# Per-expert weight loads spread over the context pass, with their own semaphores, and an earlier start for each dense set's multiply

A Trainium2 kernel in raw Bass, reviewed for correctness before it was run.

## The reference

~~~python
import numpy as np
import jax
import jax.numpy as jnp
def _softmax(x, axis=-1):
    return jax.nn.softmax(x, axis=axis)
def _gelu(x):
    return jax.nn.gelu(x, approximate=True)
def _silu(x):
    return jax.nn.silu(x)
def _sigmoid(x):
    return jax.nn.sigmoid(x)
def _layernorm(x, axis=-1, eps=1e-05):
    m = jnp.mean(x, axis=axis, keepdims=True)
    v = jnp.var(x, axis=axis, keepdims=True)
    return (x - m) / jnp.sqrt(v + eps)
def _scatter_add(tgt, idx, src, axis=0):
    return tgt.at[idx].add(src)
def _segment_sum(src, seg, n):
    return jax.ops.segment_sum(src, seg, n)
kernel_name = 'mk_gps_d1_gnn_r8_e4079a'
def setup_inputs(seed: int=0):
    np.random.seed(seed)
    _w = jnp.asarray
    def _rec_inputs():
        import jax
        import jax.numpy as jnp
        _gk = jax.random.key(seed)
        x = -0.0003713 + 1 * jax.random.normal(jax.random.fold_in(_gk, 1), (6250, 256), jnp.float32)
        src = jax.random.randint(jax.random.fold_in(_gk, 2), (200000,), 0, 6250, jnp.int32)
        dst = jax.random.randint(jax.random.fold_in(_gk, 3), (200000,), 0, 6250, jnp.int32)
        _o = jnp.argsort(dst, stable=True)
        src = src[_o]
        dst = dst[_o]
        return (x, src, dst)
    x, src, dst = _rec_inputs()
    def _L0_gnn_setup():
        import jax, jax.numpy as jnp
        import numpy as np
        N_NODES = 6250
        EPS = 1e-12
        key = jax.random.key(seed)
        k1, k2, k3 = jax.random.split(key, 3)
        d_in, d_out, n_edges = (256, 256, 100000)
        input_matrix = jax.random.normal(k1, (N_NODES, d_in), dtype=jnp.float32)
        adjacency_coo_matrix = jax.random.randint(k2, (2, n_edges), 0, N_NODES, dtype=jnp.int64)
        W = jax.random.normal(k3, (2 * d_in, d_out), dtype=jnp.float32) * (1.0 / np.sqrt(2 * d_in))
        b = jnp.zeros((d_out,), dtype=jnp.float32)
        return {'input_matrix': input_matrix, 'adjacency_coo_matrix': adjacency_coo_matrix, 'W': W, 'b': b}
    _L0_gnn_all = _L0_gnn_setup()
    _L0_gnn_in = {k: v for k, v in _L0_gnn_all.items() if k in ('W', 'b')}
    del _L0_gnn_all
    def _L0_mix_setup():
        import jax, jax.numpy as jnp
        import numpy as np
        HEADS = 8
        DIM_HEAD = 32
        SCALE = DIM_HEAD ** (-0.5)
        EPS = 1e-05
        def _layernorm_gamma(x, gamma):
            mu = jnp.mean(x, axis=-1, keepdims=True)
            var = jnp.var(x, axis=-1, keepdims=True)
            return (x - mu) * jax.lax.rsqrt(var + EPS) * gamma
        key = jax.random.key(seed)
        k1, k2, k3 = jax.random.split(key, 3)
        B, N, D = (8, 2048, 256)
        hidden = HEADS * DIM_HEAD
        x = jax.random.normal(k1, (B, N, D), dtype=jnp.float32)
        Wqkv = jax.random.normal(k2, (D, 3 * hidden), dtype=jnp.float32) * D ** (-0.5)
        Wout = jax.random.normal(k3, (hidden, D), dtype=jnp.float32) * hidden ** (-0.5)
        gamma = jnp.ones((D,), dtype=jnp.float32)
        return {'x': x, 'Wqkv': Wqkv, 'Wout': Wout, 'gamma': gamma}
    _L0_mix_all = _L0_mix_setup()
    _L0_mix_in = {k: v for k, v in _L0_mix_all.items() if k in ('Wqkv', 'Wout', 'gamma')}
    del _L0_mix_all
    def _L0_ffn_setup():
        import jax, jax.numpy as jnp
        import numpy as np
        NUM_EXPERTS = 8
        TOP_K = 2
        B, S, D = (8, 1024, 256)
        def _moe(tokens, router_w, w1, b1, w2, b2):
            N = tokens.shape[0]
            E = router_w.shape[0]
            logits = tokens.astype(jnp.float32) @ router_w.astype(jnp.float32).T
            probs = jax.nn.softmax(logits, axis=-1)
            rw, re = jax.lax.top_k(probs, TOP_K)
            if TOP_K > 1:
                rw = rw / jnp.maximum(rw.sum(-1, keepdims=True), 1e-12)
            rw = rw.astype(tokens.dtype)
            combine = jnp.zeros((N, E), tokens.dtype).at[jnp.arange(N)[:, None], re].set(rw)
            out = tokens
            for e in range(E):
                h = jax.nn.gelu(tokens @ w1[e] + b1[e], approximate=False)
                y = h @ w2[e] + b2[e]
                out = out + combine[:, e:e + 1] * y
            return out
        key = jax.random.key(seed)
        ks = jax.random.split(key, 4)
        scale = 1.0 / np.sqrt(D).astype(np.float32)
        return {'input_embeddings': jax.random.normal(ks[0], (B, S, D), jnp.float32), 'router_w': jax.random.normal(ks[1], (NUM_EXPERTS, D), jnp.float32) * scale, 'w1': jax.random.normal(ks[2], (NUM_EXPERTS, D, D), jnp.float32) * scale, 'b1': jnp.zeros((NUM_EXPERTS, D), jnp.float32), 'w2': jax.random.normal(ks[3], (NUM_EXPERTS, D, D), jnp.float32) * scale, 'b2': jnp.zeros((NUM_EXPERTS, D), jnp.float32)}
    _L0_ffn_all = _L0_ffn_setup()
    _L0_ffn_in = {k: v for k, v in _L0_ffn_all.items() if k in ('router_w', 'w1', 'b1', 'w2', 'b2')}
    del _L0_ffn_all
    return {'x': x, 'src': src, 'dst': dst, 'L0_gnn_W': _L0_gnn_in['W'], 'L0_gnn_b': _L0_gnn_in['b'], 'L0_mix_Wqkv': _L0_mix_in['Wqkv'], 'L0_mix_Wout': _L0_mix_in['Wout'], 'L0_mix_gamma': _L0_mix_in['gamma'], 'L0_ffn_router_w': _L0_ffn_in['router_w'], 'L0_ffn_w1': _L0_ffn_in['w1'], 'L0_ffn_b1': _L0_ffn_in['b1'], 'L0_ffn_w2': _L0_ffn_in['w2'], 'L0_ffn_b2': _L0_ffn_in['b2']}
def reference(x, src, dst, L0_gnn_W, L0_gnn_b, L0_mix_Wqkv, L0_mix_Wout, L0_mix_gamma, L0_ffn_router_w, L0_ffn_w1, L0_ffn_b1, L0_ffn_w2, L0_ffn_b2):
    import jax
    import jax.numpy as jnp
    def _L0_gnn_ref(input_matrix, adjacency_coo_matrix, W, b):
        import jax, jax.numpy as jnp
        import numpy as np
        N_NODES = 6250
        EPS = 1e-12
        src = adjacency_coo_matrix[0]
        dst = adjacency_coo_matrix[1]
        neigh_sum = jax.ops.segment_sum(input_matrix[src], dst, num_segments=N_NODES)
        deg = jax.ops.segment_sum(jnp.ones_like(dst, dtype=input_matrix.dtype), dst, num_segments=N_NODES)
        neigh_mean = neigh_sum / jnp.maximum(deg, 1.0)[:, None]
        h = jnp.concatenate([input_matrix, neigh_mean], axis=-1)
        out = jax.nn.relu(h @ W + b)
        norm = jnp.maximum(jnp.linalg.norm(out, axis=-1, keepdims=True), EPS)
        return out / norm
    def _L0_mix_ref(x, Wqkv, Wout, gamma):
        import jax, jax.numpy as jnp
        import numpy as np
        HEADS = 8
        DIM_HEAD = 32
        SCALE = DIM_HEAD ** (-0.5)
        EPS = 1e-05
        def _layernorm_gamma(x, gamma):
            mu = jnp.mean(x, axis=-1, keepdims=True)
            var = jnp.var(x, axis=-1, keepdims=True)
            return (x - mu) * jax.lax.rsqrt(var + EPS) * gamma
        B, N, D = x.shape
        qkv = x @ Wqkv
        q, k, v = jnp.split(qkv, 3, axis=-1)
        def to_heads(t):
            return t.reshape(B, N, HEADS, DIM_HEAD).transpose(0, 2, 1, 3)
        q, k, v = map(to_heads, (q, k, v))
        q = jax.nn.softmax(q, axis=-1) * SCALE
        k = jax.nn.softmax(k, axis=2)
        context = jnp.einsum('bhnd,bhne->bhde', k, v)
        out = jnp.einsum('bhde,bhnd->bhne', context, q)
        out = out.transpose(0, 2, 1, 3).reshape(B, N, HEADS * DIM_HEAD)
        out = out @ Wout
        return _layernorm_gamma(out, gamma)
    def _L0_ffn_ref(input_embeddings, router_w, w1, b1, w2, b2):
        import jax, jax.numpy as jnp
        import numpy as np
        NUM_EXPERTS = 8
        TOP_K = 2
        B, S, D = (8, 1024, 256)
        def _moe(tokens, router_w, w1, b1, w2, b2):
            N = tokens.shape[0]
            E = router_w.shape[0]
            logits = tokens.astype(jnp.float32) @ router_w.astype(jnp.float32).T
            probs = jax.nn.softmax(logits, axis=-1)
            rw, re = jax.lax.top_k(probs, TOP_K)
            if TOP_K > 1:
                rw = rw / jnp.maximum(rw.sum(-1, keepdims=True), 1e-12)
            rw = rw.astype(tokens.dtype)
            combine = jnp.zeros((N, E), tokens.dtype).at[jnp.arange(N)[:, None], re].set(rw)
            out = tokens
            for e in range(E):
                h = jax.nn.gelu(tokens @ w1[e] + b1[e], approximate=False)
                y = h @ w2[e] + b2[e]
                out = out + combine[:, e:e + 1] * y
            return out
        b, s, d = input_embeddings.shape
        tokens = input_embeddings.reshape(b * s, d)
        return _moe(tokens, router_w, w1, b1, w2, b2).reshape(b, s, d)
    edge_index = jnp.stack([src, dst])
    xn = _layernorm(x, axis=-1)
    x = x + _L0_gnn_ref(xn, edge_index, L0_gnn_W, L0_gnn_b) + _L0_mix_ref(xn[None], L0_mix_Wqkv, L0_mix_Wout, L0_mix_gamma)[0]
    x = x + _L0_ffn_ref(_layernorm(x, axis=-1)[None], L0_ffn_router_w, L0_ffn_w1, L0_ffn_b1, L0_ffn_w2, L0_ffn_b2)[0]
    return x
_drawn_inputs = setup_inputs
def setup_inputs(seed=0):
    import zlib
    import numpy as np
    out = dict(_drawn_inputs(seed))
    spreads = {'L0_gnn_b': (0.0, 0.579),
     'L0_mix_gamma': (1.0, 0.2),
     'L0_ffn_b1': (0.0, 0.363),
     'L0_ffn_b2': (0.0, 0.1)}
    factors = {}
    for name, (base, spread) in spreads.items():
        noise = np.random.default_rng([zlib.crc32(name.encode()), seed]).standard_normal(out[name].shape)
        drawn = base * np.exp(spread * noise) if base else spread * noise
        out[name] = jnp.asarray(drawn.astype(out[name].dtype))
    for name, factor in factors.items():
        out[name] = (out[name] * factor).astype(out[name].dtype)
    return out
~~~

## The kernel before

This version passed the check below.

Parts that the change does not touch are left out, as marked.

~~~python
from collections import namedtuple
from contextlib import ExitStack
import concourse.bass as bass
from concourse import mybir
F32 = mybir.dt.float32
F16 = mybir.dt.float16
I32 = mybir.dt.int32
U32 = mybir.dt.uint32
ALU = mybir.AluOpType
ACT = mybir.ActivationFunctionType
AX = mybir.AxisListType
P = 128
NODES = 6250
EDGES = 200000
D = 256
KC = D // P
HEADS = 8
DH = D // HEADS
EXPERTS = 8
LN_EPS = 1e-5
NORM_FLOOR = 1e-12
SCALE = DH ** -0.5
RSQRT_MAGIC = 0x5F3759DF
RSQRT_UNSCALE = -1.0 / 8192
BLOCKS = -(-NODES // P)
LAST_ROWS = NODES - (BLOCKS - 1) * P
NODES_PAD = BLOCKS * P
EDGES_PER_NODE = EDGES // NODES
TILES = BLOCKS * P * EDGES_PER_NODE // P
EDGE_TILES = -(-EDGES // P)
TILE_NODES = P // EDGES_PER_NODE
SETS = 12
GROUP_TILES, GROUP_SPAN = 2, 11
SET_GROUPS = P // GROUP_SPAN
SET_TILES = SET_GROUPS * GROUP_TILES
SET_ROWS = SET_GROUPS * GROUP_SPAN
DENSE_TILES = SETS * SET_TILES
GROUPS_IN_ALL = SETS * SET_GROUPS
KEYS = BLOCKS * GROUP_SPAN
KEY_COLS = KEYS + KEYS % 2
HALF_HI = (range(0, BLOCKS // 2), range(BLOCKS // 2, BLOCKS))
HALF_KEYS = [slice(h.start * GROUP_SPAN, h.stop * GROUP_SPAN) for h in HALF_HI]
BUILD_BUFS = 3
DOH_RING = 8
DOH_BATCH = 4
MULT_CHUNK = 7
GATHER_TILES = EDGE_TILES - DENSE_TILES
ZONE_TILES = 16
ZONES = -(-GATHER_TILES // ZONE_TILES)
ZONE_NODES = ZONE_TILES * TILE_NODES
ZONE_BACK = (P - ZONE_NODES) // 2
SET_NODES = SET_TILES * TILE_NODES
SET_BACK = (P - SET_NODES) // 2
FAR_ZONES = TILES // ZONE_TILES
SUM_COLS = NODES_PAD + P
CHUNK = 7
CHUNKS = BLOCKS // CHUNK
GROUP_CHUNKS = (range(0, 1), range(1, 3), range(3, 5), range(5, 7))
GROUPS = len(GROUP_CHUNKS)
GROUP_MOST = 2 * CHUNK
PIECES = (range(0, 7), range(7, 21), range(21, 35), range(35, 42), range(42, 49))
PIECES_OF = ((0,), (1,), (2,), (3, 4))
RING = 24
OH_RING = 16
OH_BATCH = 4
GATHERS_PER_WAIT = 8
LEAD = 8
HI_ON_VECTOR = 3
FULL_TILES, LAST_EDGES = divmod(EDGES, P)
REACH, GROUP_REACH = (P - 1) / 2, (GROUP_SPAN - 1) / 2
KV_BUFS = 4
LAG = 2
assert BLOCKS == CHUNK * CHUNKS and DENSE_TILES % DOH_BATCH == 0 and DENSE_TILES % DOH_RING == 0
C_EYE = P
C_IOTA = 384
C_MASK = 512
C_COLS = 640
WEIGHT_LOADS = 10
Q_LINKS, SPLIT_LINKS = 3, 1
HEAD_LINKS = 32
ROUTE_LINKS, PICK_LINKS = 9, 7
B1_TILES, B2_TILES = 4, 3
B1_DENSE, B2_DENSE = 2.1, 2.7
BUILD_COST, HI_COST, FINISH_COST = 0.46, 0.23, 0.6
HEAD0_TILES = (4, 4, 8)
MAIN_RATE = 2.6
Unit = namedtuple("Unit", "kind block tiles before after")
Build = namedtuple("Build", "set group")
Mult = namedtuple("Mult", "set chunk")
Finish = namedtuple("Finish", "set")
def zone_start(z):
    return TILE_NODES * (DENSE_TILES + z * ZONE_TILES) - ZONE_BACK
def set_start(s):
    return s * SET_NODES - SET_BACK
def sum_col(node):
    return node + ZONE_BACK
def zone_ends(tiles):
    return [j // ZONE_TILES for j in tiles if j % ZONE_TILES == ZONE_TILES - 1 or j == GATHER_TILES - 1]
def dense_pieces():
    pieces = []
    for s in range(SETS):
        for g in range(SET_GROUPS):
            pieces.append((BUILD_COST, Build(s, g)))
            if g == 2 and s:
                pieces.append((FINISH_COST, Finish(s - 1)))
        for h in range(0, BLOCKS, MULT_CHUNK):
            pieces.append((HI_COST * MULT_CHUNK, Mult(s, range(h, h + MULT_CHUNK))))
    return pieces + [(FINISH_COST, Finish(SETS - 1))]
def plan_b():
    units, pieces, given, spent, tile = [], dense_pieces(), 0.0, 0.0, 0
    for kind, tiles, budget in (("b1", B1_TILES, B1_DENSE), ("b2", B2_TILES, B2_DENSE)):
        for k in range(BLOCKS):
            given += budget
            now = []
            while pieces and spent < given:
                spent += pieces[0][0]
                now.append(pieces.pop(0)[1])
            half = len(now) // 2
            units.append(Unit(kind, k, range(tile, tile + tiles), now[:half], now[half:]))
            tile += tiles
    assert not pieces
    return units, tile
UNITS, B_TILES = plan_b()
B1_UNITS, B2_UNITS = UNITS[:BLOCKS], UNITS[BLOCKS:]
HEAD0_PARTS = [range(B_TILES + sum(HEAD0_TILES[:n]), B_TILES + sum(HEAD0_TILES[:n + 1])) for n in range(3)]
MAIN_TILE = HEAD0_PARTS[-1].stop
MAIN_ZONE = -(-B_TILES // ZONE_TILES) if B_TILES % ZONE_TILES else B_TILES // ZONE_TILES
def main_steps():
# ... lines 129 to 131 left out
STEPS = main_steps()
assert STEPS[-1][2].stop == GATHER_TILES
def dense_uses(pieces):
    return [("set", p.set) for p in pieces if isinstance(p, Finish)]
# ... lines 136 to 158 left out
USE = {name: n for n, name in enumerate(use_order())}
HALF_OF = {(s, g, h): (s * SET_GROUPS + g) * 2 + h for s in range(SETS) for g in range(SET_GROUPS) for h in (0, 1)}
# ... lines 161 to 166 left out
def gps_kernel(nc, x, src, dst, gnn_w, gnn_b, wqkv, wout, gamma, router_wt, w1, b1t, w2, b2, consts, out):
    with ExitStack() as ctx:
        def sb(name, cols, dt=F32, rows=P):
            return ctx.enter_context(nc.sbuf_tensor("sb_" + name, [rows, cols], dt))
        def bank(name):
            return ctx.enter_context(nc.psum_tensor("ps_" + name, [P, 512], F32))
        def sem(name):
            return ctx.enter_context(nc.semaphore(name))
        table = nc.dram_tensor("xn_table", [NODES_PAD, 2 * D], F16, kind="Internal").ap()
        xnt_dram = nc.dram_tensor("xn_transposed", [BLOCKS * P, D], F32, kind="Internal").ap()
        kv_dram = nc.dram_tensor("keys_values", [NODES_PAD, 2 * D], F32, kind="Internal").ap()
# ... lines 178 to 249 left out
        WE = EXPERTS * KC * D
        w1_sb = arena[:, 0:WE].rearrange("p (e k h) -> p e k h", e=EXPERTS, k=KC)
        w2_sb = arena[:, WE:2 * WE].rearrange("p (e k h) -> p e k h", e=EXPERTS, k=KC)
        def buf(tensor, n, first=0):
            return tensor[:, first + n * D:first + (n + 1) * D]
# ... lines 255 to 274 left out
        ctx_t = buf(stage, 13)
        k_b = [buf(stage, n) for n in range(KV_BUFS)]
        v_first = KV_BUFS * D
        v_b = [stage[:, v_first + n * (D + KC):v_first + (n + 1) * (D + KC)].rearrange("p (k c) -> p k c", k=KC)
               for n in range(KV_BUFS)]
        act_h = [buf(stage, n) for n in range(4)]
        q_turned = stage[:, 4 * D:5 * D + 1]
# ... lines 282 to 286 left out
        PLACE_SLOT = RING - 6
        place_row = ring[0:1, PLACE_SLOT * (2 * D + 1):RING * (2 * D + 1)].bitcast(F32)[:, 0:SETS * SET_ROWS]
        before_adj = adj[:, 0:BLOCKS * SET_ROWS // 2 * 2].bitcast(F32)
        far = before_adj[:, 0:TILES]
        group_rel, group_out, src_hi, src_lo = (
            before_adj[:, TILES + n * DENSE_TILES:TILES + (n + 1) * DENSE_TILES] for n in range(4))
        mean_var = small[:, 0:2 * GROUP_MOST].rearrange("p (b c) -> p b c", c=2)
        var_eps = small[:, 28:28 + GROUP_MOST]
        half_v = small[:, 56:56 + GROUP_MOST]
        far_max = small[:, 84:85]
        far_most = small[:, 83:84]
        k_col = small[:, 85:87]
        ctx_scale = small[:, 87:89]
        q_max = small[:, 89:97]
        q_sum = small[:, 97:105]
        inv_deg = small[:, 109:110]
        st6 = small[:, 110:116]
        mv = small[:, 116:118]
        sq_var = small[:, 118:120]
        inv_norms = small[:, 120:122]
        h2 = small[:, 122:124]
        st6b = small[:, 124:130]
        mvb = small[:, 130:132]
        var_b = small[:, 132:133]
        inv_b = small[:, 133:134]
        h_b = small[:, 134:135]
        logits = small[:, 136:144]
        top8 = small[:, 144:152]
        pick1 = small[:, 152:160]
        rest = small[:, 160:168]
        top8b = small[:, 168:176]
        pick2 = small[:, 176:184]
        gap = small[:, 184:185]
        tanh_gap = small[:, 185:186]
        route1 = small[:, 186:187]
        route2 = small[:, 187:188]
        combine = [small[:, 192:200], small[:, 200:208]]
        comb_part = small[:, 208:216]
        tile_i = small_i[:, 0:GROUP_MOST]
        top_i = small_i[:, 8:16].bitcast(U32)
        top_ib = small_i[:, 16:24].bitcast(U32)
        const_landed, dst_landed, idx_landed = sem("const_landed"), sem("dst_landed"), sem("idx_landed")
        x_landed = [sem(f"x_landed{c}") for c in range(CHUNKS)]
        weights_landed = sem("weights_landed")
        experts_landed = sem("experts_landed")
        passed = sem("passed")
        base_made, sums_cleared = sem("base_made"), sem("sums_cleared")
        cleared = sem("cleared")
        place_row_made = sem("place_row_made")
        stats_made = sem("stats_made")
        stat_chain, rstd_made = sem("stat_chain"), sem("rstd_made")
        xn_made, hi_made, lo_made = sem("xn_made"), sem("hi_made"), sem("lo_made")
        rows_stored = sem("rows_stored")
        far_chain, far_reduced, flag_made = sem("far_chain"), sem("far_reduced"), sem("flag_made")
        edge_chain, dist_made, rel_made = sem("edge_chain"), sem("dist_made"), sem("rel_made")
        landed = [sem(f"gather_landed{r}") for r in range(RING)]
        tiles_used = sem("tiles_used")
        onehot_made = sem("onehot_made")
        dense_onehots = sem("dense_onehots")
        half_built, half_evicted = sem("half_built"), sem("half_evicted")
        set_summed, set_copied, set_added = sem("set_summed"), sem("set_copied"), sem("set_added")
        placed = sem("placed")
        zone_copied = sem("zone_copied")
        zone_added = sem("zone_added")
        turn_filled, turn_read = sem("turn_filled"), sem("turn_read")
        pre_idx, pre_landed = sem("pre_idx"), sem("pre_landed")
        pre_chain, pre_onehots, pre_summed = sem("pre_chain"), sem("pre_onehots"), sem("pre_summed")
        pre_copied, pre_turned, pre_added = sem("pre_copied"), sem("pre_turned"), sem("pre_added")
        xb_landed = [sem("xb_landed0"), sem("xb_landed1")]
        xn_copied = sem("xn_copied")
        kv_filled = sem("kv_filled")
        kv_copied = sem("kv_copied")
        xnt_stored = [sem("xnt_stored0"), sem("xnt_stored1")]
        kv_stored = [sem("kv_stored0"), sem("kv_stored1")]
        k_maxed = sem("k_maxed")
        k_chain = sem("k_chain")
        k_landed = [sem(f"k_landed{n}") for n in range(KV_BUFS)]
        k_shifted, k_exped, context_summed = sem("k_shifted"), sem("k_exped"), sem("context_summed")
        mix_filled, mix_ready = sem("mix_filled"), sem("mix_ready")
        xnt_landed = [sem("xnt_landed0"), sem("xnt_landed1")]
        xin_landed = [sem("xin_landed0"), sem("xin_landed1")]
        proj_filled, proj_read = sem("proj_filled"), sem("proj_read")
        q_chain, q_exped, q_ready = sem("q_chain"), sem("q_exped"), sem("q_ready")
        head_chain = sem("head_chain")
        tokens_ready = sem("tokens_ready")
        route_chain, gap_made, tanh_made, combine_made = (
# ... lines 373 to 387 left out
        def _(sp):
# ... lines 389 to 401 left out
                (bias_row[:, :], gnn_b.to_broadcast([P, D])),
                (gamma_row[:, :], gamma.to_broadcast([P, D])),
                (router3, router_wt.rearrange("(k p) c -> p k c", p=P)),
                (b1_col[:, :], b1t),
                (b2_row[:, :], b2),
            ]
            assert len(loads) == WEIGHT_LOADS == 5 * (len(PIECES) - 3)
            table_rows = table.rearrange("(b p) c -> p b c", p=P)
            for n, piece in enumerate(PIECES):
                sp.wait_ge(lo_made, n + 1)
                sp.dma_start(table_rows[:, piece.start:piece.stop, :],
                             rows16[:, piece.start:piece.stop, 0:2 * D]).then_inc(rows_stored, 16)
                if n in (0, 1):
                    for to, of in loads[5 * n:5 * n + 5]:
                        sp.dma_start(to, of).then_inc(weights_landed, 16)
            def load_xb(b):
                sp.dma_start(x_b[b % 2], x[b * P:(b + 1) * P, :]).then_inc(xb_landed[b % 2], 16)
            load_xb(0)
            load_xb(1)
            for b in range(BLOCKS):
                if b + 2 < BLOCKS:
                    sp.wait_ge(xn_copied, b + 1)
                    load_xb(b + 2)
                sp.wait_ge(turn_read, USE["xn", b] + 1)
                sp.dma_start(xnt_dram[b * P:(b + 1) * P, :], xnt_b[b % 2]).then_inc(xnt_stored[b % 2], 16)
                sp.wait_ge(kv_copied, b + 1)
                sp.dma_start(kv_dram[b * P:(b + 1) * P, :], kv_b[b % 2]).then_inc(kv_stored[b % 2], 16)
            for n, uses_n in ((0, BLOCKS // 2 + 1), (1, BLOCKS // 2)):
                sp.wait_ge(kv_stored[n], 16 * uses_n)
                sp.wait_ge(xnt_stored[n], 16 * uses_n)
            sp.wait_ge(k_maxed, BLOCKS + 1)
            def load_kv(b):
                n, rows = b % KV_BUFS, rows_of(b)
                keys = kv_dram[b * P:b * P + rows, 0:D]
                values = kv_dram[b * P:b * P + rows, D:2 * D].rearrange("p (k c) -> p k c", k=KC)
                sp.dma_start(k_b[n][0:rows], keys).then_inc(k_landed[n], 16)
                sp.dma_start(v_b[n][0:rows, :, 0:P], values).then_inc(k_landed[n], 16)
            def load_block(b):
                sp.dma_start(xnt[b % 2], xnt_dram[b * P:(b + 1) * P, :]).then_inc(xnt_landed[b % 2], 16)
                sp.dma_start(x_in[b % 2], x[b * P:(b + 1) * P, :]).then_inc(xin_landed[b % 2], 16)
            last_finish = max(u.block for u in B2_UNITS if Finish(SETS - 1) in u.before + u.after)
            for b in range(KV_BUFS):
                load_kv(b)
            for b in range(BLOCKS - KV_BUFS):
                sp.wait_ge(context_summed, b + 1)
                load_kv(b + KV_BUFS)
                if b == last_finish:
                    sp.wait_ge(set_summed, SETS)
                    sp.dma_start(w1_sb, w1.rearrange("e (k p) h -> p e k h", p=P)).then_inc(experts_landed, 16)
                    load_block(0)
                    load_block(1)
                    sp.dma_start(w2_sb, w2.rearrange("e (k p) h -> p e k h", p=P)).then_inc(experts_landed, 16)
            assert last_finish < BLOCKS - KV_BUFS
            for b in range(BLOCKS):
                if b + 2 < BLOCKS:
                    sp.wait_ge(proj_filled, 2 * b + 1)
                    stand_alone(sp, passed)
                    sp.wait_ge(tokens_ready, b + 1)
                    load_block(b + 2)
                sp.wait_ge(expert_added, (b + 1) * EXPERTS)
                sp.dma_start(out[b * P:b * P + rows_of(b), :],
                             out_sb[b % 2][0:rows_of(b)]).then_inc(out_stored[b % 2], 16)
            for n in (0, 1):
                sp.wait_ge(out_stored[n], 16 * ((BLOCKS + 1 - n) // 2))
        @block.gpsimd
        def _(pool):
            ends = P * SET_TILES
            pool.iota(rel_wide[:, 0:DENSE_TILES].bitcast(I32), [[SET_NODES, SETS], [0, SET_TILES]],
                      base=set_start(0), channel_multiplier=0)
            full = (TILES - DENSE_TILES) // ZONE_TILES
            done = DENSE_TILES + full * ZONE_TILES
            pool.iota(rel_wide[:, DENSE_TILES:done].bitcast(I32), [[ZONE_NODES, full], [0, ZONE_TILES]],
                      base=zone_start(0), channel_multiplier=0)
            if done < TILES:
                pool.iota(rel_wide[:, done:TILES].bitcast(I32), [[0, TILES - done]], base=zone_start(full),
                          channel_multiplier=0)
            pool.iota(key_number.bitcast(I32), [[1, KEY_COLS]], base=0, channel_multiplier=0).then_inc(base_made, 1)
            pool.iota(row_number.bitcast(I32), [[1, GROUP_SPAN]], base=0, channel_multiplier=0).then_inc(place_row_made, 1)
            pool.wait_ge(place_row_made, 1)
            pool.tensor_copy(row_float, row_number.bitcast(I32)).then_inc(place_row_made, 1)
            pool.wait_ge(place_row_made, 2)
            pool.wait_ge(far_chain, 1)
            pool.tensor_tensor(
                place_row.rearrange("p (g c) -> p g c", c=GROUP_SPAN),
                rel_wide[0:1, 0:DENSE_TILES:GROUP_TILES].unsqueeze(2).to_broadcast([1, GROUPS_IN_ALL, GROUP_SPAN]),
                row_float.unsqueeze(1).to_broadcast([1, GROUPS_IN_ALL, GROUP_SPAN]),
                ALU.add).then_inc(place_row_made, 1)
            pool.wait_ge(idx_landed, 16)
            pool.wait_ge(cleared, 1)
            pool.wait_ge(rows_stored, 16 * len(PIECES))
            def gather(tile_idx, place, signal):
                pool.indirect_dma_start(ring3[:, place, 0:2 * D], None, table,
                                        bass.IndirectOffsetOnAxis(tile_idx, 0)).then_inc(signal, 16)
            pool.wait_ge(flag_made, 1)
# ... lines 496 to 514 left out
        def _(pe):
# ... lines 516 to 521 left out
                    first, last = place == 0, j in (z * ZONE_TILES + ZONE_TILES - 1, GATHER_TILES - 1)
                    oh, rows = onehot3[:, j % OH_RING, :], ring3[:, j % RING, :]
                    if first:
                        if z == MAIN_ZONE:
                            pe.wait_ge(set_copied, SETS)
                        wait(pe, zone_copied, z if z < MAIN_ZONE else z - 1)
                    pe.wait_ge(landed[j % RING], (j // RING + 1) * 16)
                    pe.wait_ge(onehot_made, j // OH_BATCH + 1)
                    pe.matmul(zone_bank(z)[:, 0:D], oh, rows[:, 0:D], start=first, stop=False, skip_group_check=True)
                    pe.matmul(zone_bank(z)[:, 0:D + 1], oh, rows[:, D:2 * D + 1], start=False, stop=last,
                              skip_group_check=True).then_inc(tiles_used, 1)
            def turn(use, ins):
                pe.wait_ge(turn_read, USE[use])
                for k in range(KC):
                    t = pe.transpose(turned[:, k * P:(k + 1) * P], ins[:, k * P:(k + 1) * P], eye)
                return t
            def turn_zones(tiles):
                for z in zone_ends(tiles):
                    pe.wait_ge(zone_copied, z + 1)
                    turn(("zone", z), zone_sb[z % 2]).then_inc(turn_filled, 1)
            def dense(pieces):
                for p in pieces:
                    if isinstance(p, Build):
                        build_group(p.set * SET_GROUPS + p.group)
                    elif isinstance(p, Mult):
                        multiply(p.set, p.chunk)
                    else:
                        place_set(p.set)
            def build_group(g):
                pe.wait_ge(dense_onehots, g * GROUP_TILES // DOH_BATCH + 1)
                for h in (0, 1):
                    q = g * 2 + h
                    wait(pe, half_evicted, q - BUILD_BUFS + 1)
                    keys = HALF_KEYS[h]
                    for n in range(GROUP_TILES):
                        place = (g * GROUP_TILES + n) % DOH_RING
                        mm = pe.matmul(build[q % BUILD_BUFS][:, 0:keys.stop - keys.start], lo_onehot3[:, place, :],
                                       key_onehot3[:, place, keys], start=n == 0, stop=n == GROUP_TILES - 1,
                                       skip_group_check=True)
                    mm.then_inc(half_built, 1)
            def multiply(s, chunk):
                pe.wait_ge(half_evicted, (s + 1) * SET_GROUPS * 2)
                wait(pe, set_copied, s)
                for h in chunk:
                    pe.matmul(set_sum[0:SET_ROWS, 0:D], adj3[:, h, :], rows16[:, h, 0:D], start=h == 0, stop=False,
                              skip_group_check=True)
                    mm = pe.matmul(set_sum[0:SET_ROWS, 0:D + 1], adj3[:, h, :], rows16[:, h, D:2 * D + 1],
                                   start=False, stop=h == BLOCKS - 1, skip_group_check=True)
                if chunk.stop == BLOCKS:
                    mm.then_inc(set_summed, 1)
            def place_set(s):
                pe.wait_ge(set_copied, s + 1)
                pe.wait_ge(placed, s + 1)
                pe.wait_ge(turn_read, USE["set", s])
                to = place_onehot[s % 2][0:SET_ROWS, :]
                for k in range(KC):
                    pe.matmul(turned[:, k * P:(k + 1) * P], set_sb[0:SET_ROWS, k * P:(k + 1) * P], to,
                              start=True, stop=True, skip_group_check=True)
                pe.matmul(turned[:, D:D + 1], to, set_sb[0:SET_ROWS, D:D + 1], start=True, stop=True,
                          skip_group_check=True).then_inc(turn_filled, 1)
            pe.wait_ge(far_chain, 1)
            pe.matmul(turned[:, 0:GROUPS_IN_ALL], ones[0:1, :], rel_wide[0:1, 0:DENSE_TILES:GROUP_TILES],
                      start=True, stop=True, skip_group_check=True).then_inc(turn_filled, 1)
            pe.wait_ge(place_row_made, 3)
            pe.wait_ge(turn_read, USE["place"])
            for s in range(SETS):
                mm = pe.matmul(turned[0:SET_ROWS, 2 * P + s:2 * P + s + 1],
                               place_row[:, s * SET_ROWS:(s + 1) * SET_ROWS], ones[0:1, 0:1],
                               start=True, stop=True, skip_group_check=True)
            mm.then_inc(turn_filled, 1)
            pe.wait_ge(far_reduced, 1)
            pe.wait_ge(turn_read, USE["flag"])
            pe.matmul(turned[0:1, 0:1], far_max, ones[:, 0:1], start=True, stop=True).then_inc(turn_filled, 1)
            pe.wait_ge(flag_made, 1)
            some_far = pe.value_load(flag[0:1, 0:1], min_val=0, max_val=P * NODES_PAD)
            with pe.If(some_far > 0):
                with pe.Fori(0, FAR_ZONES) as z:
                    pe.wait_ge(pre_landed, (z + 1) * (16 * ZONE_TILES))
                    stand_alone(pe, passed)
                    with pe.Fori(0, BLOCKS) as w:
                        n = z * BLOCKS + w
                        pe.wait_ge(pre_onehots, n + 1)
                        for j in range(ZONE_TILES):
# ... lines 605 to 639 left out
            def add_context(b):
                n, rows = b % KV_BUFS, rows_of(b)
                pe.wait_ge(k_exped, b + 1)
                for c in range(KC):
# ... lines 644 to 662 left out
                if sets:
                    pe.wait_ge(set_added, sets[-1] + 1)
                if zones:
                    pe.wait_ge(zone_added, zones[-1] + 1)
                turn(("q", b), q_soft)
                parts = [(set_start(s), set_deg[:, s:s + 1]) for s in sets]
                parts += [(zone_start(z), zone_deg[:, z:z + 1]) for z in zones]
                for n, (start, degrees) in enumerate(parts):
                    move = start - b * P
                    mm = pe.matmul(turned[:, D:D + 1], shifted16[:, P - move:2 * P - move], degrees,
                                   start=n == 0, stop=n == len(parts) - 1, skip_group_check=True)
                mm.then_inc(turn_filled, 1)
            def mix(b):
                pe.wait_ge(turn_read, USE["q", b] + 1)
                pe.wait_ge(proj_read, 2 * b + 1)
                for c in range(KC):
                    pe.matmul(proj[:, 0:D], sums3[:, c, sum_col(b * P):sum_col(b * P) + P], w_nb3[:, c, :],
                              start=c == 0, stop=c == KC - 1, skip_group_check=True)
                for c in range(KC):
                    mm = pe.matmul(proj[:, D:2 * D], halves(q_turned[:, 0:D])[:, c, :], w_mix3[:, c, :],
                                   start=c == 0, stop=c == KC - 1, skip_group_check=True)
                mm.then_inc(proj_filled, 1)
            def turn_tokens(b):
                pe.wait_ge(tokens_ready, b + 1)
                turn(("tokens", b), tokens).then_inc(turn_filled, 1)
            def route(b):
                pe.wait_ge(turn_read, USE["logits", b])
                for c in range(KC):
                    mm = pe.matmul(turned[:, 0:EXPERTS], halves(tokens_t[b % 2])[:, c, :], router3[:, c, :],
                                   start=c == 0, stop=c == KC - 1, skip_group_check=True)
                mm.then_inc(turn_filled, 1)
            def turn_combine(b):
                pe.wait_ge(turn_read, USE["combine", b])
                pe.wait_ge(combine_made, b + 1)
                pe.transpose(turned[0:EXPERTS, 0:P], combine[b % 2], eye).then_inc(turn_filled, 1)
            def add_b2(b):
                pe.wait_ge(turn_read, USE["bias", b])
                pe.matmul(turned[:, 0:D], combine_t, b2_row[:, :], start=True, stop=True,
                          skip_group_check=True).then_inc(turn_filled, 1)
            def up(b, e):
                wait(pe, hidden_act, b * EXPERTS + e - 1)
                for j in range(KC):
                    for c in range(KC):
                        mm = pe.matmul(hidden[e % 2][:, j * P:(j + 1) * P],
                                       w1_sb[:, e, c, j * P:(j + 1) * P], halves(tokens_t[b % 2])[:, c, :],
                                       start=c == 0, stop=c == KC - 1, skip_group_check=True)
                mm.then_inc(hidden_filled, 1)
            def down(n):
                e = n % EXPERTS
                pe.wait_ge(hidden_act, n + 1)
                wait(pe, expert_added, n - 1)
                for c in range(KC):
                    mm = pe.matmul(expert[e % 2][:, 0:D], halves(act_h[e % len(act_h)])[:, c, :], w2_sb[:, e, c, :],
                                   start=c == 0, stop=c == KC - 1, skip_group_check=True)
                mm.then_inc(expert_filled, 1)
            project(0)
            sum_tiles(HEAD0_PARTS[0])
            turn_zones(HEAD0_PARTS[0])
            turn_q(0)
            pe.wait_ge(k_chain, 6)
            turn("context", ctx_sb).then_inc(turn_filled, 1)
            sum_tiles(HEAD0_PARTS[1])
            pe.wait_ge(turn_read, USE["context"] + 1)
            pe.wait_ge(proj_read, 1)
            for c in range(KC):
                mm = pe.matmul(proj[:, c * D:(c + 1) * D], halves(ctx_t)[:, c, :], w_out3[:, c, :],
                               start=True, stop=True, skip_group_check=True)
            mm.then_inc(mix_filled, 1)
            turn_zones(HEAD0_PARTS[1])
            pe.wait_ge(mix_ready, 1)
            mix(0)
            sum_tiles(HEAD0_PARTS[2])
            turn_zones(HEAD0_PARTS[2])
            turn_tokens(0)
            project(1)
            pe.wait_ge(experts_landed, 32)
            for m, e, tiles in STEPS:
                nxt, after = m + 1 < BLOCKS, m + 2 < BLOCKS
                sum_tiles(tiles)
                if e == 0:
                    route(m)
                if e == 2:
                    if nxt:
                        mix(m + 1)
                    turn_combine(m)
                if e == 3:
                    add_b2(m)
                up(m, e)
                if m * EXPERTS + e >= LAG:
                    down(m * EXPERTS + e - LAG)
                if e == 1 and nxt:
                    turn_q(m + 1)
                turn_zones(tiles)
                if e == EXPERTS - 1:
                    if after:
                        project(m + 2)
                    if nxt:
                        turn_tokens(m + 1)
            for n in range(BLOCKS * EXPERTS - LAG, BLOCKS * EXPERTS):
                down(n)
        @block.scalar
        def _(act):
            def clear_sums(n):
                act.wait_ge(lo_made, n + 1)
                last = n == len(PIECES) - 1
                cols = sums[:, PIECES[n].start * D:KC * SUM_COLS if last else PIECES[n].stop * D]
                act.activation(cols, zeros[:, 0:1].to_broadcast([P, cols.shape[1]]),
                               ACT.Copy).then_inc(sums_cleared, 1)
            for g in range(GROUPS):
                act.wait_ge(rstd_made, g + 1)
                for n in PIECES_OF[g]:
                    for b in PIECES[n]:
                        xb = xn_all[:, b, :]
                        ins = act.activation(xb, xb, ACT.Identity, bias=shift[:, b:b + 1], scale=rstd[:, b:b + 1])
                    ins.then_inc(xn_made, 1)
                    if n < HI_ON_VECTOR:
                        act.wait_ge(xn_made, n + 1)
# ... lines 780 to 796 left out
            def dense(pieces):
                for p in pieces:
                    if isinstance(p, Build):
                        for h in (0, 1):
                            q = (p.set * SET_GROUPS + p.group) * 2 + h
                            act.wait_ge(half_built, q + 1)
                            to = adj3[:, HALF_HI[h].start:HALF_HI[h].stop,
                                      p.group * GROUP_SPAN:(p.group + 1) * GROUP_SPAN]
                            keys = HALF_KEYS[h].stop - HALF_KEYS[h].start
                            act.activation(to, build[q % BUILD_BUFS][:, 0:keys].rearrange(
                                "p (h c) -> p h c", c=GROUP_SPAN), ACT.Copy).then_inc(half_evicted, 1)
                    elif isinstance(p, Mult) and p.chunk.stop == BLOCKS:
                        act.wait_ge(set_summed, p.set + 1)
                        if p.set:
# ... lines 811 to 832 left out
            def exp_keys(b):
                n, rows = b % KV_BUFS, rows_of(b)
                act.wait_ge(k_shifted, b + 1)
                act.activation(k_b[n][0:rows], k_b[n][0:rows], ACT.Exp).then_inc(k_exped, 1)
# ... lines 837 to 884 left out
        def _(dve):
# ... lines 886 to 1100 left out
            def dense(pieces):
                for p in pieces:
                    if isinstance(p, Build):
                        t = (p.set * SET_GROUPS + p.group + 1) * GROUP_TILES
                        if t % DOH_BATCH == 0:
                            make_dense_onehots(t // DOH_BATCH - 1 + dense_lead)
                    elif isinstance(p, Mult):
                        if p.chunk.start == 0:
                            if p.set >= 2:
                                dve.wait_ge(turn_filled, USE["set", p.set - 2] + 1)
# ... lines 1111 to 1152 left out
            for n in range(2):
                dve.wait_ge(kv_stored[n], 16 * ((BLOCKS + 1 - n) // 2))
            for n in range(KV_BUFS):
                ins = dve.memset(v_b[n][:, :, P:P + 1], 1.0)
            chain.link(ins)
# ... lines 1158 to 1163 left out
            def shift_keys(b):
                n, rows = b % KV_BUFS, rows_of(b)
                dve.wait_ge(k_landed[n], b // KV_BUFS * 32 + 32)
                dve.tensor_tensor(k_b[n][0:rows], k_b[n][0:rows], k_max_row[0:rows],
                                  ALU.subtract).then_inc(k_shifted, 1)
# ... lines 1169 to 1179 left out
            def split_projection(b):
# ... lines 1181 to 1184 left out
                dve.tensor_tensor(by_head(q_soft), by_head(proj[:, D:2 * D]),
                                  q_max.unsqueeze(2).to_broadcast([P, HEADS, DH]),
                                  ALU.subtract).then_inc(proj_read, 1)
                assert chain.links == SPLIT_LINKS
            def soften_q(b):
                chain = Chain(q_chain, b * Q_LINKS, SPLIT_LINKS)
# ... lines 1191 to 1234 left out
            def start_output(b, chain):
                dve.wait_ge(tokens_ready, b + 1)
                wait(dve, out_stored[b % 2], b // 2 * 16)
                chain.link(dve.tensor_tensor(out_sb[b % 2], x_mid, tokens, ALU.add))
                assert chain.links == HEAD_LINKS
            def pick(b, meanwhile):
                chain = Chain(route_chain, b * ROUTE_LINKS)
# ... lines 1242 to 1255 left out
                chain.link(dve.tensor_scalar(pick2, iota_e, top_ib[:, 0:1], None, ALU.is_equal), meanwhile)
                assert chain.links == PICK_LINKS
            def weigh(b):
                chain = Chain(route_chain, b * ROUTE_LINKS, PICK_LINKS)
# ... lines 1260 to 1263 left out
                dve.scalar_tensor_tensor(out=combine[b % 2], in0=pick2, scalar=route2, in1=comb_part,
                                         op0=ALU.mult, op1=ALU.add).then_inc(combine_made, 1)
                assert chain.links == ROUTE_LINKS
                dve.wait_ge(combine_made, b + 1)
            def add_expert(n):
# ... lines 1269 to 1355 left out
def kernel(x, src, dst, L0_gnn_W, L0_gnn_b, L0_mix_Wqkv, L0_mix_Wout, L0_mix_gamma, L0_ffn_router_w,
# ... lines 1357 to 1366 left out
    arrays = {
# ... lines 1368 to 1375 left out
        "router_wt": np.ascontiguousarray(np.asarray(L0_ffn_router_w).T),
        "w1": np.asarray(L0_ffn_w1),
        "b1t": np.ascontiguousarray(np.asarray(L0_ffn_b1).reshape(EXPERTS * KC, P).T),
        "w2": np.asarray(L0_ffn_w2),
        "b2": np.asarray(L0_ffn_b2),
        "consts": constants(),
    }
    nc = bacc.Bacc("TRN2", target_bir_lowering=False, num_devices=1)
    args = [nc.dram_tensor(name, a.shape, mybir.dt.from_np(a.dtype), kind="ExternalInput").ap()
            for name, a in arrays.items()]
    out = nc.dram_tensor("out", (NODES, D), F32, kind="ExternalOutput").ap()
# ... lines 1387 to 1390 left out
~~~

## The change

The two large expert-weight loads become sixteen smaller ones, a w1 and w2 pair per expert. Six pairs are issued between the key/value loads that follow the last dense set, and the last two pairs after those loads. Each expert has its own semaphore, so the tensor engine waits only for the expert it is about to use instead of for all weights before the main steps. Separately, the first chunks of each set's multiply start before the last half-group has been evicted, because they read only the first half of the adjacency.

~~~diff
--- before.py
+++ after.py
@@ -83,8 +83,9 @@
 B1_DENSE, B2_DENSE = 2.1, 2.7
 BUILD_COST, HI_COST, FINISH_COST = 0.46, 0.23, 0.6
 HEAD0_TILES = (4, 4, 8)
 MAIN_RATE = 2.6
+EARLY_EXPERTS = 6
 Unit = namedtuple("Unit", "kind block tiles before after")
 Build = namedtuple("Build", "set group")
 Mult = namedtuple("Mult", "set chunk")
 Finish = namedtuple("Finish", "set")
@@ -327,9 +328,9 @@
         top_ib = small_i[:, 16:24].bitcast(U32)
         const_landed, dst_landed, idx_landed = sem("const_landed"), sem("dst_landed"), sem("idx_landed")
         x_landed = [sem(f"x_landed{c}") for c in range(CHUNKS)]
         weights_landed = sem("weights_landed")
-        experts_landed = sem("experts_landed")
+        experts_landed = [sem(f"expert_landed{e}") for e in range(EXPERTS)]
         passed = sem("passed")
         base_made, sums_cleared = sem("base_made"), sem("sums_cleared")
         cleared = sem("cleared")
         place_row_made = sem("place_row_made")
@@ -439,20 +440,25 @@
             def load_block(b):
                 sp.dma_start(xnt[b % 2], xnt_dram[b * P:(b + 1) * P, :]).then_inc(xnt_landed[b % 2], 16)
                 sp.dma_start(x_in[b % 2], x[b * P:(b + 1) * P, :]).then_inc(xin_landed[b % 2], 16)
             last_finish = max(u.block for u in B2_UNITS if Finish(SETS - 1) in u.before + u.after)
+            def load_expert(e):
+                sp.dma_start(w1_sb[:, e, :, :], w1[e].rearrange("(k p) h -> p k h", p=P)).then_inc(experts_landed[e], 16)
+                sp.dma_start(w2_sb[:, e, :, :], w2[e].rearrange("(k p) h -> p k h", p=P)).then_inc(experts_landed[e], 16)
             for b in range(KV_BUFS):
                 load_kv(b)
             for b in range(BLOCKS - KV_BUFS):
                 sp.wait_ge(context_summed, b + 1)
                 load_kv(b + KV_BUFS)
                 if b == last_finish:
                     sp.wait_ge(set_summed, SETS)
-                    sp.dma_start(w1_sb, w1.rearrange("e (k p) h -> p e k h", p=P)).then_inc(experts_landed, 16)
                     load_block(0)
                     load_block(1)
-                    sp.dma_start(w2_sb, w2.rearrange("e (k p) h -> p e k h", p=P)).then_inc(experts_landed, 16)
-            assert last_finish < BLOCKS - KV_BUFS
+                if last_finish < b <= last_finish + EARLY_EXPERTS:
+                    load_expert(b - last_finish - 1)
+            for e in range(EARLY_EXPERTS, EXPERTS):
+                load_expert(e)
+            assert last_finish + EARLY_EXPERTS < BLOCKS - KV_BUFS
             for b in range(BLOCKS):
                 if b + 2 < BLOCKS:
                     sp.wait_ge(proj_filled, 2 * b + 1)
                     stand_alone(sp, passed)
@@ -559,9 +565,10 @@
                                        key_onehot3[:, place, keys], start=n == 0, stop=n == GROUP_TILES - 1,
                                        skip_group_check=True)
                     mm.then_inc(half_built, 1)
             def multiply(s, chunk):
-                pe.wait_ge(half_evicted, (s + 1) * SET_GROUPS * 2)
+                first_half = chunk.stop <= HALF_HI[0].stop
+                pe.wait_ge(half_evicted, (s + 1) * SET_GROUPS * 2 - first_half)
                 wait(pe, set_copied, s)
                 for h in chunk:
                     pe.matmul(set_sum[0:SET_ROWS, 0:D], adj3[:, h, :], rows16[:, h, 0:D], start=h == 0, stop=False,
                               skip_group_check=True)
@@ -700,8 +707,10 @@
                 pe.matmul(turned[:, 0:D], combine_t, b2_row[:, :], start=True, stop=True,
                           skip_group_check=True).then_inc(turn_filled, 1)
             def up(b, e):
                 wait(pe, hidden_act, b * EXPERTS + e - 1)
+                if b == 0:
+                    pe.wait_ge(experts_landed[e], 32)
                 for j in range(KC):
                     for c in range(KC):
                         mm = pe.matmul(hidden[e % 2][:, j * P:(j + 1) * P],
                                        w1_sb[:, e, c, j * P:(j + 1) * P], halves(tokens_t[b % 2])[:, c, :],
@@ -734,9 +743,8 @@
             sum_tiles(HEAD0_PARTS[2])
             turn_zones(HEAD0_PARTS[2])
             turn_tokens(0)
             project(1)
-            pe.wait_ge(experts_landed, 32)
             for m, e, tiles in STEPS:
                 nxt, after = m + 1 < BLOCKS, m + 2 < BLOCKS
                 sum_tiles(tiles)
                 if e == 0:
~~~

## The check

The check is the build for the chip, then a run in the instruction-level simulator with its race detector on. The run must end, and the outputs must be finite and agree with the reference within bounds. The ways it can end:

A. it passes
B. a data race: two accesses to the same memory (SBUF, PSUM or DRAM) that nothing orders, a PSUM bank conflict among them
C. a semaphore race: a wait that different increments can meet, or an increment or clear that is not ordered with a wait and can change what the wait sees
D. deadlock or hang: instructions wait on each other for ever, whether the build finds the cycle, the simulator stops, or the run times out
E. NaN or inf turns up in an output or on the way
F. wrong values: finite, but they differ from the reference by more than the check allows
G. a read of memory that was never written or still holds another tile's data, or an access out of bounds
H. the build refuses the kernel: no space, an operand or instruction that the hardware rules do not allow, or a check of the builder such as low-precision accumulation
I. the chip stops the program with an error

## The review, before the run

**Relaxed wait in `multiply` (the least trusted place).**
- `SET_GROUPS` is 128 // 11 = 11, so one set has 22 halves.
- `HALF_HI` is 0..23 and 24..48. Chunks are 7 wide, so `chunk.stop <= 24` holds for stops 7, 14 and 21. The straddling chunk 21..27 keeps the full wait.
- ScalarE evicts in order, `for h in (0, 1)` inside each group. The one half not waited for is therefore q = 22s+21, with h = 1 of group 10.
- That half writes `adj3[:, 24:49, 110:121]`. The early chunks read `adj3[:, 0:21, :]`.
- With 121 columns per block, reads end at element 2541 and the outstanding write starts at 24·121+110 = 3014. The two stay disjoint even as bounding intervals.
- Every first-half write has q ≤ 22s+20, which a count of 22s+21 covers. `half_evicted` is raised by ScalarE in the shown code, one per half, so each value has one meaning.
- Halves 20 and 21 of a set are adjacent in ScalarE's stream, so PE loses no other ordering.

**PSUM in the new overlap.**
- PE now writes `set_sum` while ScalarE may still read `build[q % 3]`.
- `set_sum` cannot share a build bank. The earlier version already built set s+1 while ScalarE copied `set_sum`, with only `half_evicted` guarding the build banks.
- `wait(pe, set_copied, s)` still protects `set_sum` itself.

**Overwriting `adj` for the next set.** ScalarE's first eviction of set s+1 waits for `half_built`. PE raises it after all of set s's multiplies in program order. This is unchanged.

**Arena reuse.** `w1_sb` and `w2_sb` take the same 2·4096 arena columns. Every `load_expert` comes after `sp.wait_ge(set_summed, SETS)` in SP's stream and later than the old loads, so every earlier arena reader stays ordered. `load_block(0)` and `load_block(1)` keep the same waits.

**Loop trips.**
- Dense cost is 12·16.33 + 12·0.6 = 203.16. The last `Finish` is popped once `given` exceeds 202.56.
- 102.9 + 2.7·37 = 202.8, so `last_finish` = 36.
- Experts 0..5 load at b = 37..42, inside `range(45)`. Experts 6 and 7 load after the loop.
- The assertion 36 + 6 < 45 holds. Each expert is loaded exactly once.

**Semaphore counts.** Each `experts_landed[e]` gets 16 from w1 and 16 from w2. The wait of 32 is the full total, so no partial completion can satisfy it.

**Who waits before reading.**
- `up(0, e)` waits before the first read of `w1_sb[:, e]`.
- `down(n)` reads `w2_sb[:, e]` later in PE order, after `up` of the same expert (`LAG` = 2), so it is covered. Blocks b > 0 are covered by the same earlier waits.

**Removal of the global wait.**
- Before the first new wait, only step 0's `sum_tiles` and `route(0)` run.
- `sum_tiles` has its `landed`, `onehot_made` and `zone_copied` waits, and `MAIN_ZONE` = 22 already begins in head 0. `route` waits on `turn_read`; `router3` comes under `weights_landed`.
- The first `hidden` or `expert` bank write still follows a wait on an SP load issued later than the old ones.

**Deadlock.** The new loads add no SP waits. Experts 6 and 7 need `context_summed` ≥ 45, which PE reaches in the B2 units before any `up`. The `multiply` wait only became weaker.

**Shapes and build.**
- `w1[e].rearrange("(k p) h -> p k h")` and `w1_sb[:, e, :, :]` are both [128, 2, 256] fp32 with 1 KiB runs.
- Indexing with fewer indices than dimensions is already used, as in `k_b[n][0:rows]`.
- `first_half` is a Python bool, so the wait value is a plain int.
- Seven more semaphores bring the total to roughly 125 of the 256 on the core, of which some are reserved. A leftover scalar use of `experts_landed` in unseen code would break the build, but none appears in the visible code.

**Numerics.** The operands and the order of accumulation do not change.

Chances: A 93%, B 2%, C 1%, D 1%, E 0.5%, F 0.5%, G 0.5%, H 1%, I 0.5%.

Forecast: A

## The result

The version passed the check. It also gave the right result on a Trainium2 chip.

## Why

**The earlier start of `multiply`.** `SET_GROUPS` is 128 // 11 = 11, so a set has 22 halves, numbered q = 22s to 22s+21. The early chunks wait for `(s + 1) * SET_GROUPS * 2 - first_half`, which is 22s+21. ScalarE evicts in order, h = 0 then h = 1 within each group, so that count covers every half up to q = 22s+20. The one half left out is group 10, h = 1.

That half writes only blocks 24 to 48 of `adj3`, since `HALF_HI[0].stop` is 49 // 2 = 24. The chunks with the lower wait are those with `chunk.stop <= 24`: stops 7, 14 and 21, which read blocks 0 to 20. The chunk 21 to 27 straddles the border and keeps the full wait. PE therefore never reads a block that the outstanding eviction may still write.

Two small slips would have broken it. Testing `chunk.start` instead of `chunk.stop` would have let the straddling chunk read blocks 24 to 27 in columns 110 to 120 while ScalarE writes them. Subtracting 2 would have left group 10's h = 0 half uncovered as well, and the early chunks do read that one. Neither was run.

**Banks and `adj` reuse.** `wait(pe, set_copied, s)` still keeps `set_sum` from being overwritten before it is copied. The new overlap is PE writing `set_sum` while ScalarE reads a `build` bank. The earlier, passing version already let PE build set s+1 while ScalarE could still be copying `set_sum`, so they very likely lie in different banks. The next set's evictions wait on `half_built`, which PE raises after this set's multiplies in its own order.

**Expert weights over the arena.** All loads follow `sp.wait_ge(set_summed, SETS)` in SP's stream. The last `Finish` is planned when the budget passes 202.56. Since 102.9 + 2.7·37 = 202.8, `last_finish` is 36. Experts 0 to 5 are issued at b = 37 to 42, inside `range(45)`, and experts 6 and 7 after that loop. Each expert is loaded once, no earlier than the old loads were. Loading before the `set_summed` wait would probably have overwritten arena contents still in use; the arena's other users are not printed, and this was not run.

**The per-expert wait.** Each `experts_landed[e]` receives 16 from `w1` and 16 from `w2`, and `up` waits for 32 when b is 0. The Trainium skill's DMA page says that only the full count shows all data landed, and that two transfers sharing one semaphore can fill a partial count between them. A wait for 16 would therefore have been unsafe; 32 is the whole total.

`down` has no wait on `experts_landed`. It reads `w2_sb[:, e]` later in PE order than `up` of the same expert, because of `LAG`, so it is covered. Later blocks come after the waits of block 0 in PE order, and each expert is loaded once, so they need no new wait.

**No cycle.** In SP's key/value loop, the iterations after `last_finish` wait only on `context_summed`, up to 45. By the plan PE reaches that in the B2 units, before its first `up`, though the lines that raise it are left out.

**Not settled.** The bank of `set_sum`, the definition of `adj3` and the other users of the arena are in lines left out. The pass is consistent with the reading above but does not show those lines. No run times the version, so whether the change gains speed is open.

## On a chip

A simulator pass leaves open what the chip itself does; the Trainium skill's PSUM page says the hardware does not arbitrate PSUM bank conflicts but reports an error and may return wrong data. Here the chip also gave the right result, though a single reported result does not cover every timing.

## The review in hindsight

The forecast was right. The deciding step was naming the single half that the lowered count leaves out: "The one half not waited for is therefore q = 22s+21, with h = 1 of group 10." It then set that half's blocks 24 to 48 against blocks 0 to 20 of the early chunks, and noted that the straddling chunk keeps the full wait. That closes the lowered count on the adjacency. The other weakened wait, the removed global wait for the expert weights, the review judged separately.

The count of 32 per expert, the placing of `down` after `up`, and `last_finish` = 36 were each worked out from printed lines.

The figures 2541 and 3014 assume 121 columns per block in `adj3`, whose definition is left out. The block ranges alone carry the argument, so nothing hangs on them. There is no real flaw to name.

## What to carry to other kernels

When a wait is lowered by one, identify exactly which producer step the new count leaves out, then compare the region it writes with what each early consumer reads, straddling chunks included. When loads move later into reused memory, check that they still follow the old reuse guard and that every reader, including those without a wait of their own, comes after the new wait in its engine's order.
